# A change to a kernel

A Trainium2 kernel in raw Bass. Each change is traced through the code before it is run; then its result is given, and at the end why.

## The inputs

From the reference program:

~~~python
kernel_name = 'mk_macaron_d1_jaxref_r4_ead143'
_drawn_inputs = setup_inputs
def setup_inputs(seed: int=0):
    np.random.seed(seed)
    _w = jnp.asarray
    def _L0_attn_setup():
        import jax, jax.numpy as jnp
        import numpy as np
        B, T, D, H = (1, 1024, 256, 16)
        HD = D // H
        W_LOCAL = 64
        N_GLOBAL = 64
        key = jax.random.key(seed)
        ks = jax.random.split(key, 7)
        s = 0.02
        return {'hidden_states': jax.random.normal(ks[0], (B, T, D), dtype=jnp.float32), 'Wqkv': jax.random.normal(ks[1], (D, 3 * D), dtype=jnp.float32) * s, 'bqkv': jnp.zeros((3 * D,), dtype=jnp.float32), 'Wout': jax.random.normal(ks[2], (D, D), dtype=jnp.float32) * s, 'bout': jnp.zeros((D,), dtype=jnp.float32), 'Wg': jax.random.normal(ks[3], (D, 1), dtype=jnp.float32) * s, 'bg': jnp.zeros((1,), dtype=jnp.float32)}
    _L0_attn_in = _L0_attn_setup()
    def _L0_ffn_setup():
        import jax, jax.numpy as jnp
        import numpy as np
        import math
        EMBED_DIM = 256
        FFN_DIM = 1024
        N_EXPERTS = 8
        TOP_K = 2
        CAP_FACTOR = 1.25
        key = jax.random.key(seed)
        k0, k1, k2, k3 = jax.random.split(key, 4)
        B, S = (4, 512)
        x = jax.random.normal(k0, (B, S, EMBED_DIM), dtype=jnp.float32)
        Wr = jax.random.normal(k1, (EMBED_DIM, N_EXPERTS), dtype=jnp.float32) * 0.02
        W1 = jax.random.normal(k2, (N_EXPERTS, EMBED_DIM, FFN_DIM), dtype=jnp.float32) * 0.02
        W2 = jax.random.normal(k3, (N_EXPERTS, FFN_DIM, EMBED_DIM), dtype=jnp.float32) * 0.02
        return {'x': x, 'Wr': Wr, 'W1': W1, 'W2': W2}
    _L0_ffn_in = _L0_ffn_setup()
    _d = {'L0_attn_hidden_states': _L0_attn_in['hidden_states'], 'L0_attn_Wqkv': _L0_attn_in['Wqkv'], 'L0_attn_bqkv': _L0_attn_in['bqkv'], 'L0_attn_Wout': _L0_attn_in['Wout'], 'L0_attn_bout': _L0_attn_in['bout'], 'L0_attn_Wg': _L0_attn_in['Wg'], 'L0_attn_bg': _L0_attn_in['bg'], 'L0_ffn_Wr': _L0_ffn_in['Wr'], 'L0_ffn_W1': _L0_ffn_in['W1'], 'L0_ffn_W2': _L0_ffn_in['W2']}
    _x0 = _d['L0_attn_hidden_states']
    _d['L0_attn_hidden_states'] = jax.random.normal(jax.random.fold_in(jax.random.key(seed), 1), (4, 2048, 256), dtype=_x0.dtype)
    del _x0
    return _d
def setup_inputs(seed=0):
    import zlib
    import numpy as np
    out = dict(_drawn_inputs(seed))
    spreads = {'L0_attn_bqkv': (0.0, 0.1), 'L0_attn_bout': (0.0, 0.1)}
    factors = {'L0_attn_Wqkv': 6.934, 'L0_attn_Wg': 8.0}
    for name, (base, spread) in spreads.items():
        noise = np.random.default_rng([zlib.crc32(name.encode()), seed]).standard_normal(out[name].shape)
        drawn = base * np.exp(spread * noise) if base else spread * noise
        out[name] = jnp.asarray(drawn.astype(out[name].dtype))
    for name, factor in factors.items():
        out[name] = (out[name] * factor).astype(out[name].dtype)
    return out
~~~

## The kernel

This version passes the check below. Parts that the changes do not touch are left out, as marked.

~~~python
import concourse.bass as bass
from concourse import mybir
from contextlib import ExitStack
FP32, FP16, BF16, I32 = mybir.dt.float32, mybir.dt.float16, mybir.dt.bfloat16, mybir.dt.int32
ALU = mybir.AluOpType
ACT = mybir.ActivationFunctionType
AX = mybir.AxisListType
P = 128
BATCH, SEQ, D = 4, 2048, 256
TOK = BATCH * SEQ
HEADS, HD = 16, 16
PAIRS = HEADS // 2
WINDOW = 64
N_GLOBAL = 64
EXPERTS, FFN, TOP_K = 8, 1024, 2
CAP = -(-TOK * TOP_K * 5 // (4 * EXPERTS))
EPS = 1e-5
KD = D // P
KF = FFN // P
GROUP = 4
GTOK = GROUP * P
GROUPS = TOK // GTOK
SLOTS = 256
HALVES = SLOTS // P
TILES = (TOK * TOP_K + EXPERTS * (SLOTS - 1)) // SLOTS
FULL_TILES = TOK * TOP_K // SLOTS
# ... lines 27 to 36 left out
WORDS = 4
W_FFN = 32.0
# ... lines 39 to 43 left out
class Memory:
# ... lines 45 to 48 left out
    def sb(self, name, shape, dt=FP32):
        return self.ctx.enter_context(self.nc.sbuf_tensor(f"{self.phase}_{name}", shape, dt))
    def ps(self, name, shape=(P, 512), dt=FP32):
        return self.ctx.enter_context(self.nc.psum_tensor(f"{self.phase}_{name}", list(shape), dt))
    def sem(self, name):
        s = Memory.part.enter_context(self.nc.semaphore(f"{self.phase}_{name}"))
        self.semaphores.append(s)
        return s
    def lasting_sem(self, name):
        return self.ctx.enter_context(self.nc.semaphore(name))
class Chain:
    def __init__(self, eng, sem, base=0):
        self.eng, self.sem, self.base, self.n = eng, sem, base, 0
    def __call__(self, ins):
        self.n += 1
        ins.then_inc(self.sem, 1)
        self.eng.wait_ge(self.sem, self.base + self.n)
def constants(m):
    c = {}
    c["ident"] = m.sb("ident", [P, P])
# ... lines 69 to 78 left out
    c["in_use"] = m.sb("in_use", [1, TILES], I32)
    c["tail_of"] = m.sb("tail_of", [1, EXPERTS], I32)
    c["list_out"] = [m.lasting_sem(f"list_out{b}") for b in range(2)]
    for w in (1, 2):
        for name in (f"x_in{w}", f"added{w}"):
            c[name] = [[m.lasting_sem(f"{name}_{b}{h}") for h in range(HALVES)] for b in range(2)]
    c["w1"] = m.sb("w1", [P, EXPERTS, 2, KD * FFN], FP16)
# ... lines 86 to 102 left out
X_BUFS, XN_BUFS, W_BUFS, ROOT_BUFS = 4, 2, 3, 4
# ... lines 104 to 126 left out
def router_phase(nc, ctx, c, scratch, which, x_src, acc_d, weights, spent, cap=CAP):
# ... lines 128 to 130 left out
    two = range(2)
    x = [m.sb(f"x{b}", [P, GROUP, D]) for b in range(X_BUFS)]
    xn = [m.sb(f"xn{b}", [P, GROUP, D]) for b in range(XN_BUFS)]
    xnT = [m.sb(f"xnT{b}", [P, KD, GTOK]) for b in two]
    wr = m.sb("wr", [P, KD, EXPERTS])
    before = m.sb("before", [P, P], BF16)
# ... lines 137 to 158 left out
    psT = [m.ps(f"psT{k}") for k in range(KD)]
# ... lines 160 to 165 left out
    ordered, ORDER_LINKS = m.sem("ordered"), 3
    stats_ready, mean_ready, ve_ready, rstd_ready, shift_ready = (
        m.sem("stats_ready"), m.sem("mean_ready"), m.sem("ve_ready"), m.sem("rstd_ready"), m.sem("shift_ready"))
    xn_ready, turned, kept = m.sem("xn_ready"), m.sem("turned"), m.sem("kept")
# ... lines 170 to 225 left out
    with nc.Block() as block:
        @block.sync
        def _(sp):
# ... lines 229 to 243 left out
            def load_weights(n):
                w, e, parts = (weights["w1"], n // 2, KD) if n % 2 == 0 else (weights["w2"], n // 2, KF)
# ... lines 246 to 259 left out
            def fill_lists(name, done):
                for n in range(LIST_PAD // (P * SLOTS)):
                    sp.dma_start(scratch[name][n * P * SLOTS:(n + 1) * P * SLOTS, :].rearrange(
                        "(p s) e -> p s e", p=P), empty[:, :, :]).then_inc(done, 16)
                sp.dma_start(scratch[name][LIST_PAD:LIST_PAD + SLOTS, :].rearrange("(p s) e -> p s e", p=1),
                             empty[0:1, :, :]).then_inc(done, 16)
# ... lines 266 to 323 left out
        def _(pool):
# ... lines 325 to 344 left out
            for done in spent:
                pool.sem_clear(done)
# ... lines 347 to 372 left out
        def _(act):
            if not first_time:
# ... lines 375 to 378 left out
                act.activation(wout[:, 0, :, :], wout32[:, :, :], ACT.Copy, scale=W_ATT).then_inc(wout_hi, 1)
# ... lines 380 to 385 left out
            def normalise(g):
                b, n = g % XN_BUFS, g // XN_BUFS
                act.wait_ge(shift_ready, g + 1)
                if n > 0:
                    act.wait_ge(turned, g - XN_BUFS + 1)
                for j in range(GROUP):
                    ins = act.activation(xn[b][:, j, :], x[g % X_BUFS][:, j, :], ACT.Identity,
                                         scale=line[g % ROOT_BUFS][:, j, 0:1], bias=line[g % ROOT_BUFS][:, j, 1:2])
                ins.then_inc(xn_ready, 1)
            def keep(g):
                act.wait_ge(turned, g + 1)
# ... lines 397 to 401 left out
            def roots(g):
# ... lines 403 to 405 left out
                act.activation(root[g % 2][:, :], root[g % 2][:, :], ACT.Exp, scale=-0.5).then_inc(rstd_ready, 1)
# ... lines 407 to 409 left out
            def weights_high(n):
                act.wait_ge(w_in[n % W_BUFS], 16 * (n // W_BUFS) + 16)
                act.activation(w_parts[n % 2][:, n // 2, 0, :], w32[n % W_BUFS][:, :], ACT.Copy,
                               scale=W_FFN).then_inc(w_hi, 1)
# ... lines 414 to 428 left out
        def _(pe):
# ... lines 430 to 462 left out
            def turn(g):
# ... lines 464 to 468 left out
                for j in range(GROUP):
                    for k in range(KD):
                        ins = pe.transpose(psT[k][:, j * P:(j + 1) * P], xn[g % XN_BUFS][:, j, k * P:(k + 1) * P],
                                           c["ident"][:, :])
                ins.then_inc(turned, 1)
            def score(g):
# ... lines 475 to 479 left out
                for j in range(GROUP):
                    for k in range(KD):
                        ins = pe.matmul(psR[g % 2][:, j * EXPERTS:(j + 1) * EXPERTS],
                                        xnT[g % 2][:, k, j * P:(j + 1) * P],
                                        wr[:, k, :], start=(k == 0), stop=(k == KD - 1))
# ... lines 485 to 503 left out
            def copy_high(n):
# ... lines 505 to 507 left out
                for q in range(4):
                    ins = pe.matmul(psW[:, q, :], c["ident16"][:, :],
                                    w_parts[n % 2][:, n // 2, 0, q * FFN // 2:(q + 1) * FFN // 2], start=True, stop=True)
# ... lines 511 to 528 left out
        def _(dve):
            if not first_time:
                dve.wait_ge(wout_hi, 1)
                link = Chain(dve, bias_rows)
                link(dve.scalar_tensor_tensor(bout_lo[:, :], bout32[:, :], W_ATT, bout_hi[:, :],
                                              ALU.mult, ALU.subtract))
# ... lines 535 to 537 left out
                dve.scalar_tensor_tensor(wout[:, 1, :, :], wout32[:, :, :], W_ATT, wout[:, 0, :, :],
                                         ALU.mult, ALU.subtract).then_inc(wout_lo, 1)
# ... lines 540 to 543 left out
            def attention_low(g):
                dve.wait_ge(at_hi, g + 1)
                for k in range(KD):
                    ins = dve.tensor_tensor(atT[1][:, k, :], psA[k][:, :], atT[0][:, k, :], ALU.subtract)
# ... lines 548 to 556 left out
            def statistics(g):
# ... lines 558 to 566 left out
                dve.nop(nofuse=True)
# ... lines 568 to 584 left out
            def weights_low(n):
                dve.wait_ge(w_copied, n + 1)
                dve.scalar_tensor_tensor(w_parts[n % 2][:, n // 2, 1, :].rearrange("p (q n) -> p q n", q=4),
                                         w32[n % W_BUFS][:, :].rearrange("p (q n) -> p q n", q=4), W_FFN,
                                         psW[:, :, :], ALU.mult, ALU.subtract).then_inc(w_lo, 1)
            def choose(g):
# ... lines 591 to 594 left out
                for k in two:
# ... lines 596 to 598 left out
                    link(dve.tensor_tensor(below, of[:, :, :], wide(best[:, k, :]), ALU.subtract))
# ... lines 600 to 608 left out
                dve.tensor_tensor(ex[b][:, :, EXPERTS], best[:, 1, :], best[:, 0, :],
                                  ALU.subtract).then_inc(exp_in, 1)
# ... lines 611 to 660 left out
            link(dve.tensor_tensor(c["count"][:, :], run[:, :], c["base"][:, :], ALU.subtract))
# ... lines 662 to 664 left out
            link(dve.tensor_scalar(counts_i[:, :], count, float(SLOTS - 1), None, ALU.add))
            link(dve.tensor_scalar(counts_i[:, :], counts_i[:, :], SLOTS.bit_length() - 1, None,
# ... lines 667 to 669 left out
            link(dve.tensor_scalar(counts_i[:, :], counts_i[:, :], SLOTS.bit_length() - 1, None,
                                   ALU.arith_shift_right))
            link(dve.scalar_tensor_tensor(c["tail_of"][:, :], counts_i[:, :], float(SLOTS), c["base"][0:1, :],
# ... lines 673 to 681 left out
            link(dve.tensor_tensor(begin[:, :], tile[:, :], begin[:, :], ALU.subtract))
            link(dve.tensor_scalar(begin[:, :], begin[:, :], float(SLOTS), float(-LIST_PAD), ALU.mult, ALU.add))
# ... lines 684 to 688 left out
            link(dve.tensor_copy(c["in_use"][:, :], live[:, :]))
SEARCH_BITS = 31
SEARCH_LINKS = 5
def capacity_phase(nc, ctx, c, scratch, which, cap=CAP):
# ... lines 693 to 710 left out
    ps = m.ps("ps", [P, 512])
# ... lines 712 to 716 left out
    with nc.Block() as block:
        @block.gpsimd
        def _(pool):
            flag = pool.value_load(over_cap[0:1, 0:1], min_val=0, max_val=1)
            with pool.If(flag > 0):
# ... lines 722 to 736 left out
        def _(dve):
            flag = dve.value_load(over_cap[0:1, 0:1], min_val=0, max_val=1)
            with dve.If(flag > 0):
# ... lines 740 to 745 left out
                with dve.Fori(0, SEARCH_BITS) as i:
# ... lines 747 to 751 left out
                    t(dve.tensor_scalar(enough[:, :], ps[:, 0:1], float(cap), -1.0, ALU.is_ge, ALU.mult))
# ... lines 753 to 764 left out
                s(dve.tensor_scalar(room[:, :], ps[:, 0:1], -1.0, float(cap), ALU.mult, ALU.add))
                s(dve.tensor_tensor(room[:, :], room[:, :], ps[:, 1:2], ALU.subtract))
# ... lines 767 to 772 left out
        def _(pe):
            flag = pe.value_load(over_cap[0:1, 0:1], min_val=0, max_val=1)
            with pe.If(flag > 0):
                with pe.Fori(0, SEARCH_BITS) as i:
                    pe.wait_ge(rows_ready, i + 1)
                    pe.matmul(ps[:, 0:1], same[:, :], in_row[:, 0:1], start=True, stop=True).then_inc(sums_ready, 1)
                pe.wait_ge(rows_ready, SEARCH_BITS + 1)
                pe.matmul(ps[:, 0:1], same[:, :], in_row[:, 0:1], start=True, stop=True)
                pe.matmul(ps[:, 1:2], earlier[:, :], in_row[:, 1:2], start=True, stop=True).then_inc(sums_ready, 1)
        @block.sync
        def _(sp):
            flag = sp.value_load(over_cap[0:1, 0:1], min_val=0, max_val=1)
            with sp.If(flag > 0):
# ... lines 786 to 788 left out
                sp.wait_ge(entries_out, 16)
def ffn_phase(nc, ctx, c, scratch, which, x_src, acc_d):
    m = Memory(nc, ctx, f"ffn{which}")
    list_d = scratch[f"list{which}"]
    spare_rows = acc_d.shape[0] > TOK
    two = range(2)
    PAIRS_F = KF // 2
    wanted = [m.sb(f"wanted{b}", [P, HALVES, WORDS], I32) for b in two]
# ... lines 797 to 812 stand in the diff
    h_hi = [m.sem(f"h_hi{f}") for f in range(PAIRS_F)]
    h_lo = [m.sem(f"h_lo{f}") for f in range(PAIRS_F)]
    if not spare_rows:
        tail = m.sb("tail", [P, EXPERTS, HALVES, WORDS], I32)
        token = m.sb("token", [P, EXPERTS, HALVES])
        before = m.sb("before", [P, EXPERTS, HALVES])
        unused = m.sb("unused", [P, EXPERTS, HALVES])
        other = m.sb("other", [P, EXPERTS, HALVES])
        slot = m.sb("slot", [P, HALVES])
        number = m.sb("number", [P, SLOTS])
        under = [m.sb(f"under{b}", [P, HALVES, SLOTS], BF16) for b in two]
        one = m.sb("one", [P, 1], BF16)
        tail_in, tail_set, tail_out, counting = m.sem("tail_in"), m.sem("tail_set"), m.sem("tail_out"), m.sem("counting")
        under_ready, under_summed, tail_ready = m.sem("under_ready"), m.sem("under_summed"), m.sem("tail_ready")
    def tile_loop(eng, body, between=None):
        with eng.Fori(0, FULL_TILES // 2) as i:
            for b in two:
# ... lines 830 to 838 stand in the diff
        return list_d[bass.ds(first, SLOTS), :].rearrange("(h p) e -> p h e", p=P)
    def load_tails(eng, experts):
        for e in experts:
            eng.dma_start(tail[:, e, :, :], tail_rows(eng, e)).then_inc(tail_in, 16)
    def follows(n, by):
        return not isinstance(n, int) or n + by < TILES
    with nc.Block() as block:
        @block.sync
        def _(sp):
            def load_entries(dst, n, done):
                start = sp.value_load(c["start_of"][0:1, bass.ds(n, 1)], min_val=0, max_val=LIST_PAD)
                sp.dma_start(dst[:, :, :],
                             list_d[bass.ds(start, SLOTS), :].rearrange("(h p) e -> p h e", p=P)).then_inc(done, 16)
            def tile(n, i, b):
                if follows(n, 2):
                    sp.wait_ge(normal[b], i + 1)
                    load_entries(wanted[b], n + 2, wanted_in[b])
# ... lines 856 to 863 stand in the diff
                for e in range(EXPERTS):
                    sp.dma_start(tail_rows(sp, e), tail[:, e, :, :]).then_inc(tail_out, 16)
                sp.wait_ge(tail_out, 16 * EXPERTS)
            tile_loop(sp, tile)
        @block.gpsimd
# ... lines 869 to 875 stand in the diff
                        out=x[b][:, h, :], out_offset=None, in_=x_src[:, :],
                        in_offset=bass.IndirectOffsetOnAxis(ap=source[b][:, h:h + 1], axis=0)
                    ).then_inc(x_in[b][h], 16)
            def tile(n, i, b):
                if follows(n, 2):
                    gather(i + 1, b)
                pool.wait_ge(y_ready[b], i + 1)
                pool.wait_ge(entry_in[b], 16 * i + 16)
                for h in two:
                    pool.wait_ge(added[1 - b][h], 16 * (i + b))
                pool.nop(nofuse=True)
# ... lines 887 to 889 left out
                        out_offset=bass.IndirectOffsetOnAxis(ap=entry[b][:, h, 0:1], axis=0)
                    ).then_inc(added[b][h], 16)
                if isinstance(n, int):
                    landed(n)
            def landed(n):
                for t in (n - 1, n):
                    for h in two:
                        pool.wait_ge(added[t % 2][h], 16 * (t // 2 + 1))
# ... lines 898 to 903 stand in the diff
                pool.iota(number[:, :], pattern=[[1, SLOTS]], base=0, channel_multiplier=0,
                          allow_small_or_imprecise_dtypes=True).then_inc(tail_set, 1)
                pool.memset(one[:, :], 1.0).then_inc(tail_set, 1)
            for b in two:
                gather(0, b)
# ... lines 909 to 930 stand in the diff
                    for f in two:
                        col = (2 * f2 + f) * P
# ... lines 933 to 944 stand in the diff
                        if h == 0 and f % 2 == 0:
                            pe.wait_ge(h_hi[f // 2], n + 1)
                            pe.wait_ge(h_lo[f // 2], n + 1)
                        for wh, hh in terms:
                            ins = pe.matmul(psY[b][:, h * D:(h + 1) * D], hT[b][hh][:, f, h * P:(h + 1) * P],
                                            w2[:, wh, f * D:(f + 1) * D],
                                            start=(f == 0 and (wh, hh) == terms[0]),
                                            stop=(f == KF - 1 and (wh, hh) == terms[-1]))
                ins.then_inc(summed[b], 1)
            def count_under():
                pe.wait_ge(tail_set, 3)
                for e in range(EXPERTS):
                    pe.wait_ge(under_ready, e + 1)
                    for n in two:
                        for h in two:
                            ins = pe.matmul(psY[1][:, e * HALVES + n:e * HALVES + n + 1],
                                            under[e % 2][:, h, n * P:(n + 1) * P], one[:, :],
                                            start=(h == 0), stop=(h == 1))
                    ins.then_inc(under_summed, 1)
            def stir(times):
# ... lines 965 to 971 stand in the diff
            tile_loop(pe, tile)
        @block.scalar
        def _(act):
            if not spare_rows:
                load_tails(act, range(EXPERTS // 2, EXPERTS))
# ... lines 977 to 992 stand in the diff
                    act.activation(hT[b][0][:, 2 * f2:2 * f2 + 2, :].rearrange("p f n -> p (f n)"),
# ... lines 994 to 1001 stand in the diff
                    act.wait_ge(added[b][h], 16 * i)
                for h in two:
                    ins = act.activation(y[b][:, h, :], psY[b][:, h * D:(h + 1) * D], ACT.Copy,
                                         scale=entry[b][:, h, 1:2].bitcast(FP32))
# ... lines 1006 to 1012 stand in the diff
            def sources(i, b):
                dve.wait_ge(wanted_in[b], 16 * i + 16)
                for h in two:
                    dve.wait_ge(x_in[b][h], 16 * i)
# ... lines 1017 to 1026 stand in the diff
                    dve.scalar_tensor_tensor(
# ... lines 1028 to 1035 stand in the diff
                link = Chain(dve, counting)
                dve.wait_ge(tail_set, 3)
                dve.wait_ge(tail_in, 16 * EXPERTS)
                link(dve.tensor_copy(token[:, :, :], tail[:, :, :, 0]))
                link(dve.tensor_tensor(before[:, :, :], token[:, :, :],
                                       slot[:, :].unsqueeze(1).to_broadcast([P, EXPERTS, HALVES]), ALU.subtract))
                dve.tensor_scalar(unused[:, :, :], token[:, :, :], float(TOK), None, ALU.is_ge)
                for e in range(EXPERTS):
# ... lines 1044 to 1050 left out
                link(dve.tensor_tensor(other[:, :, :], psY[1][:, 0:EXPERTS * HALVES].rearrange(
                    "p (e h) -> p e h", e=EXPERTS), slot[:, :].unsqueeze(1).to_broadcast([P, EXPERTS, HALVES]), ALU.add))
                link(dve.tensor_tensor(other[:, :, :], other[:, :, :], token[:, :, :], ALU.subtract))
# ... lines 1054 to 1057 left out
            tokens_lo(0, 0)
# ... lines 1059 to 1061 left out
def qkv_phase(nc, ctx, c, scratch, weights, spent):
    m = Memory(nc, ctx, "qkv")
    two = range(2)
    NG = 3 * D + 1
    W_COLUMNS = ((0, D, W_ATT), (D, 2 * D, W_ATT * SCORE_SCALE), (2 * D, NG, W_ATT))
    x = [m.sb(f"x{b}", [P, GROUP, D]) for b in two]
    xn = [m.sb(f"xn{b}", [P, GROUP, D]) for b in two]
    xT = [[m.sb(f"xT{b}{h}", [P, KD, GTOK], FP16) for h in two] for b in two]
# ... lines 1070 to 1073 left out
    shift = [m.sb(f"shift{b}", [P, GROUP]) for b in two]
    w32 = m.sb("w32", [P, KD, NG])
    w = m.sb("w", [P, 2, KD, NG + 1], FP16)
    bias_qk = m.sb("bias_qk", [P, 4])
    bias_v = m.sb("bias_v", [P, D])
    bias_g = m.sb("bias_g", [P, 1])
    qk = [m.sb(f"qk{b}", [P, 4, 2, GTOK], FP16) for b in two]
    v32 = [m.sb(f"v32{b}", [P, GROUP, D]) for b in two]
    vrow = [m.sb(f"vrow{b}", [P, GROUP, VROW], FP16) for b in two]
    z = [m.sb(f"z{b}", [P, GROUP]) for b in two]
    gate = [m.sb(f"gate{b}", [P, GROUP, 2]) for b in two]
    psT = [m.ps(f"psT{k}") for k in range(KD)]
    psQ = [m.ps(f"psQ{k}") for k in two]
    psV = [m.ps(f"psV{k}") for k in range(GROUP)]
    def both(name):
        return [m.sem(f"{name}{b}") for b in two]
    stats_ready, mean_ready, z_ready, gate_there = (
        both("stats_ready"), both("mean_ready"), both("z_ready"), both("gate_there"))
    w_in, w_hi, w_lo, consts, chain = m.sem("w_in"), m.sem("w_hi"), m.sem("w_lo"), m.sem("consts"), m.sem("chain")
    x_in, ve_ready, rstd_ready, shift_ready, xn_ready = (
        both("x_in"), both("ve_ready"), both("rstd_ready"), both("shift_ready"), both("xn_ready"))
    turned, xT_hi, xT_lo = both("turned"), both("xT_hi"), both("xT_lo")
    qk_sum, qk_hi, qk_lo = both("qk_sum"), both("qk_hi"), both("qk_lo")
    qk_out, v_out, gate_out = both("qk_out"), both("v_out"), both("gate_out")
    v_sum, v_ready, v_hi, v_rows = both("v_sum"), both("v_ready"), both("v_hi"), both("v_rows")
    exp_ready, gate_ready = both("exp_ready"), both("gate_ready")
# ... lines 1100 to 1103 left out
    with nc.Block() as block:
        @block.sync
        def _(sp):
            sp.dma_start(w32[:, :, 0:3 * D], weights["wqkv"].rearrange("(k p) n -> p k n", p=P)).then_inc(w_in, 16)
            sp.dma_start(w32[:, :, 3 * D:NG], weights["wg"].rearrange("(k p) n -> p k n", p=P),
                         allow_slow_non_contiguous=True).then_inc(w_in, 16)
            sp.dma_start(bias_qk[:, :], weights["bqkv"][0:2 * D].rearrange("(c p) -> p c", p=P),
                         allow_slow_non_contiguous=True).then_inc(w_in, 16)
            sp.dma_start(bias_v[:, :], weights["bqkv"][2 * D:3 * D].partition_broadcast(P)).then_inc(w_in, 16)
# ... lines 1113 to 1117 left out
            def store(i, s):
# ... lines 1119 to 1121 left out
                for half in two:
                    rows = scratch["qs" if half == 0 else "ks"].rearrange("(r p h) t -> r p h t", h=2, p=P)
                    first = tok if half == 0 else padded
                    for r in range(KD):
# ... lines 1126 to 1145 left out
        def _(pool):
# ... lines 1147 to 1160 left out
            def split_values(i, s):
# ... lines 1162 to 1164 left out
                pool.nop(nofuse=True)
                for part in two:
                    for j in range(GROUP):
# ... lines 1168 to 1172 left out
                        else:
                            ins = pool.tensor_tensor(lo, v, hi, ALU.subtract)
# ... lines 1175 to 1178 left out
            def step(i, s):
                if group_exists(i, s + 2):
                    root(i, s + 2)
                if s == -1:
                    for done in spent:
                        pool.sem_clear(done)
# ... lines 1185 to 1188 left out
        def _(act):
            act.wait_ge(w_in, 80)
            for lo, hi, scale in W_COLUMNS:
                ins = act.activation(w[:, 0, :, lo:hi], w32[:, :, lo:hi], ACT.Copy, scale=scale)
            ins.then_inc(w_hi, 1)
            def normalise(i, s):
                i, b = group_turn(i, s)
                act.wait_ge(shift_ready[b], i + 1)
                act.wait_ge(turned[b], i)
                for j in range(GROUP):
                    ins = act.activation(xn[b][:, j, :], x[b][:, j, :], ACT.Identity,
                                         scale=rstd[b][:, j:j + 1], bias=shift[b][:, j:j + 1])
                ins.then_inc(xn_ready[b], 1)
            def high(i, s):
                i, b = group_turn(i, s)
                act.wait_ge(turned[b], i + 1)
                for k in range(KD):
                    ins = act.activation(xT[b][0][:, k, :], psT[k][:, :], ACT.Copy)
                ins.then_inc(xT_hi[b], 1)
            def queries_keys(i, s):
                i, b = group_turn(i, s)
                act.wait_ge(qk_out[b], 64 * i)
                for n in range(4):
                    act.wait_ge(qk_sum[n % 2], 4 * i + 2 * b + n // 2 + 1)
                    act.activation(qk[b][:, n, 0, :], psQ[n % 2][:, :], ACT.Identity,
                                   bias=bias_qk[:, n:n + 1]).then_inc(qk_hi[n % 2], 1)
            def gates(i, s):
                i, b = group_turn(i, s)
                act.wait_ge(v_ready[b], i + 1)
                for j in range(GROUP):
                    ins = act.activation(z[b][:, j:j + 1], psV[j][:, D:D + 1], ACT.Exp, scale=-1.0,
                                         bias=bias_g[:, :])
# ... lines 1221 to 1232 left out
        def _(pe):
            pe.wait_ge(w_lo, 1)
            terms = ((0, 0), (0, 1), (1, 0))
            def turn(i, s):
                i, b = group_turn(i, s)
                pe.wait_ge(xn_ready[b], i + 1)
                pe.wait_ge(xT_lo[1 - b], i + b)
                for j in range(GROUP):
                    for k in range(KD):
                        ins = pe.transpose(psT[k][:, j * P:(j + 1) * P], xn[b][:, j, k * P:(k + 1) * P],
                                           c["ident"][:, :])
                ins.then_inc(turned[b], 1)
            def queries_keys(i, s):
                i, b = group_turn(i, s)
                pe.wait_ge(xT_lo[b], i + 1)
                for n in range(4):
                    pe.wait_ge(qk_lo[n % 2], 4 * i + 2 * b + n // 2)
                    for k in range(KD):
                        for wh, xh in terms:
                            ins = pe.matmul(psQ[n % 2][:, :], w[:, wh, k, n * P:(n + 1) * P], xT[b][xh][:, k, :],
                                            start=(k == 0 and (wh, xh) == terms[0]),
                                            stop=(k == KD - 1 and (wh, xh) == terms[-1]))
                    ins.then_inc(qk_sum[n % 2], 1)
            def values(i, s):
                i, b = group_turn(i, s)
                pe.wait_ge(exp_ready[1 - b], i + b)
                for j in range(GROUP):
                    for k in range(KD):
                        for wh, xh in terms:
                            ins = pe.matmul(psV[j][:, 0:D + 1], xT[b][xh][:, k, j * P:(j + 1) * P],
                                            w[:, wh, k, 2 * D:NG],
                                            start=(k == 0 and (wh, xh) == terms[0]),
                                            stop=(k == KD - 1 and (wh, xh) == terms[-1]))
# ... lines 1266 to 1275 left out
        def _(dve):
            def weights_low():
                dve.wait_ge(w_hi, 1)
                for lo, hi, scale in W_COLUMNS:
                    ins = dve.scalar_tensor_tensor(w[:, 1, :, lo:hi], w32[:, :, lo:hi], scale, w[:, 0, :, lo:hi],
                                                   ALU.mult, ALU.subtract)
# ... lines 1282 to 1292 left out
            def variance(i, s):
                i, b = group_turn(i, s)
                dve.wait_ge(stats_ready[b], i + 1)
                dve.nop(nofuse=True)
# ... lines 1297 to 1302 left out
            def shifts(i, s):
                i, b = group_turn(i, s)
                dve.wait_ge(rstd_ready[b], i + 1)
                dve.scalar_tensor_tensor(shift[b][:, :], mv[b][:, :, 0], -1.0, rstd[b][:, :],
                                         ALU.mult, ALU.mult).then_inc(shift_ready[b], 1)
            def low(i, s):
                i, b = group_turn(i, s)
                dve.wait_ge(xT_hi[b], i + 1)
                for k in range(KD):
                    ins = dve.tensor_tensor(xT[b][1][:, k, :], psT[k][:, :], xT[b][0][:, k, :], ALU.subtract)
                ins.then_inc(xT_lo[b], 1)
            def queries_keys(i, s, chunks):
                i, b = group_turn(i, s)
                for n in chunks:
                    dve.wait_ge(qk_hi[n % 2], 4 * i + 2 * b + n // 2 + 1)
                    dve.scalar_tensor_tensor(qk[b][:, n, 1, :], psQ[n % 2][:, :], bias_qk[:, n:n + 1],
                                             qk[b][:, n, 0, :], ALU.add, ALU.subtract).then_inc(qk_lo[n % 2], 1)
            def values(i, s):
# ... lines 1321 to 1323 left out
                for j in range(GROUP):
                    ins = dve.tensor_tensor(v32[b][:, j, :], psV[j][:, 0:D], bias_v[:, :], ALU.add)
# ... lines 1326 to 1356 left out
def attention_phase(nc, ctx, c, scratch, spent):
    m = Memory(nc, ctx, "att")
    two, four = range(2), range(4)
# ... lines 1360 to 1376 left out
    shift = [m.sb(f"shift{b}", [P, 2, 2]) for b in two]
# ... lines 1378 to 1383 left out
    parts = [m.sb(f"parts{b}", [P, 4, 2, HD]) for b in two]
    out = [m.sb(f"out{b}", [P, TILES_S, 2, 2, 2, HD]) for b in two]
    psS = m.ps("psS", [P, 4, 512])
    psT = [m.ps(f"psT{b}", [P, 4, P]) for b in two]
    psO = [m.ps(f"psO{b}", [P, 512]) for b in two]
    GLOBAL = 2 * LOCAL
    def both(name):
        return [m.sem(f"{name}{b}") for b in two]
# ... lines 1392 to 1396 left out
    scored, exped, used = each("scored"), each("exped"), each("used")
    peaked, lowered, exped_g = both("peaked"), both("lowered"), both("exped_g")
    inverted, shared = both("inverted"), both("shared")
    turned, kept, split, p_hi = both("turned"), both("kept"), both("split"), m.sem("p_hi")
# ... lines 1401 to 1439 left out
    with nc.Block() as block:
        @block.gpsimd
        def _(pool):
# ... lines 1443 to 1449 left out
            for done in spent:
                pool.sem_clear(done)
            def split_high(i, s):
# ... lines 1453 to 1456 left out
                pool.wait_ge(used[s % 4], use(i, s, 4))
# ... lines 1458 to 1461 left out
                pool.tensor_tensor(probT[s % 4][1][:, :, :].rearrange("p k n -> p (k n)"), prob32[b][:, :],
                                   probT[s % 4][0][:, :, :].rearrange("p k n -> p (k n)"),
                                   ALU.subtract).then_inc(split[BY_POOL], 1)
# ... lines 1465 to 1482 left out
        def _(sp):
# ... lines 1484 to 1547 left out
            def turn_over(i, new_batch):
                for b in two:
# ... lines 1550 to 1553 left out
                    sp.wait_ge(used[3], use(i, DUOS_S * (b + 1) - 1, 4) + 1)
# ... lines 1555 to 1568 left out
        def _(pe):
# ... lines 1570 to 1588 left out
            def turn(i, s):
# ... lines 1590 to 1599 left out
                pe.transpose(psT[b][:, 3, :], probG[s // 2 % 2][:, b, :, :].rearrange("p u n -> p (u n)"),
                             c["ident"][:, :]).then_inc(turned[b], 1)
            def values(i, s):
# ... lines 1603 to 1609 left out
                pe.wait_ge(split[by(s)], split_so_far(i, s) + 1)
# ... lines 1611 to 1625 left out
                ins.then_inc(used[s % 4], 1)
# ... lines 1627 to 1638 left out
        def _(act):
            def keep(i, s):
                i, s = duo(i, s)
                b, n = s % 2, split_so_far(i, s)
                act.wait_ge(turned[b], use(i, s, 2) + 1)
                if by(s) == BY_DVE:
                    act.wait_ge(used[s % 4], use(i, s, 4))
                    dst = probT[s % 4][0][:, :, :].rearrange("p k n -> p (k n)")
                else:
                    if reused(i, s):
                        act.wait_ge(split[BY_POOL], n - 1)
                    dst = prob32[sum(by(m) == BY_POOL for m in range(s)) % 2][:, :]
                act.activation(dst, psT[b][:, :, :].rearrange("p k n -> p (k n)"), ACT.Copy).then_inc(kept[by(s)], 1)
            def exps(i, s):
# ... lines 1653 to 1655 left out
                if reused(i, s):
                    act.wait_ge(turned[s % 2], use(i, s, 2) - 1)
                for u in two:
                    ins = act.activation(prob[bank][:, u * LOCAL:(u + 1) * LOCAL], psS[:, bank, u * LOCAL:(u + 1) * LOCAL], ACT.Exp,
                                         bias=shift[s // 2 % 2][:, s % 2, u:u + 1])
# ... lines 1661 to 1684 left out
        def _(dve):
# ... lines 1686 to 1708 left out
            def lower_global(i, s):
# ... lines 1710 to 1712 left out
                if reused(i, s):
                    dve.wait_ge(turned[0], use(i, s, 2) - 1)
                dve.tensor_tensor(probG[b][:, :, :, :], scores_global(s),
                                  peak[b][:, :, :].unsqueeze(3).to_broadcast([P, 2, 2, N_GLOBAL]),
                                  ALU.subtract).then_inc(lowered[b], 1)
            def low(i, s):
                i, s = duo(i, s)
                dve.wait_ge(kept[BY_DVE], split_so_far(i, s) + 1)
                dve.tensor_tensor(probT[s % 4][1][:, :, :].rearrange("p k n -> p (k n)"),
                                  psT[s % 2][:, :, :].rearrange("p k n -> p (k n)"),
                                  probT[s % 4][0][:, :, :].rearrange("p k n -> p (k n)"),
                                  ALU.subtract).then_inc(split[BY_DVE], 1)
# ... lines 1725 to 1731 left out
            def invert(i, s):
                _, _, b, n, sums = bank_of(i, s)
                dve.wait_ge(used[s % 4], n + 1)
# ... lines 1735 to 1767 left out
def macaron(nc, x, wqkv, bqkv, wout, bout, wg, bg, wr, w1, w2, out):
# ... lines 1769 to 1782 left out
    with ExitStack() as ctx:
# ... lines 1784 to 1794 left out
        used = list(Memory.semaphores)
# ... lines 1796 to 1799 left out
        used = list(Memory.semaphores)
# ... lines 1801 to 1804 left out
        used = list(Memory.semaphores)
# ... lines 1806 to 1826 left out
~~~

## The check

Each version is built for the chip and then run in the instruction-level simulator with its race detector on. The run must end, and the outputs must be finite and agree with the reference within bounds. A version can fail by a data race, a semaphore race, a deadlock, NaN or inf, wrong values, a read of memory that it has not written, or a refusal by the build. The simulator fills memory that was never written with NaN and refuses most reads of bytes that still belong to an earlier tile.

## Change 1, to the kernel above

~~~diff
--- before.py
+++ after.py
@@ -797,16 +797,17 @@
     source = [m.sb(f"source{b}", [P, HALVES], I32) for b in two]
     entry = [m.sb(f"entry{b}", [P, HALVES, WORDS], I32) for b in two]
     x = [m.sb(f"x{b}", [P, HALVES, D]) for b in two]
-    xT = [[m.sb(f"xT{b}{h}", [P, KD, SLOTS], FP16) for h in two] for b in two]
+    xn = [m.sb(f"xn{b}", [P, HALVES, D]) for b in two]
+    parts = [m.sb(f"parts{b}", [P, HALVES, 2, D], FP16) for b in two]
+    xT = [m.sb(f"xT{b}", [P, 2, KD, SLOTS], FP16) for b in two]
     hT = [[m.sb(f"hT{b}{h}", [P, KF, SLOTS], FP16) for h in two] for b in two]
     y = [m.sb(f"y{b}", [P, HALVES, D]) for b in two]
-    psT = m.ps("psT")
     psH = [m.ps(f"psH{f}") for f in range(PAIRS_F)]
     psY = [m.ps(f"psY{b}") for b in two]
     def both(name):
         return [m.sem(f"{name}{b}") for b in two]
     wanted_in, source_ready, normal = both("wanted_in"), both("source_ready"), both("normal")
-    entry_in, turned, xT_hi, xT_lo = both("entry_in"), both("turned"), both("xT_hi"), both("xT_lo")
+    entry_in, split, turned = both("entry_in"), both("split"), both("turned")
     summed, y_ready = both("summed"), both("y_ready")
     x_in, added = c[f"x_in{which}"], c[f"added{which}"]
     hidden = [m.sem(f"hidden{f}") for f in range(PAIRS_F)]
@@ -830,9 +831,10 @@
                 body(2 * i + b, i, b)
         if between is not None:
             between()
-        for n in range(FULL_TILES, TILES):
-            used = eng.value_load(c["in_use"][0:1, n:n + 1], min_val=0, max_val=1)
-            with eng.If(used > 0):
+        with ExitStack() as nested:
+            for n in range(FULL_TILES, TILES):
+                used = eng.value_load(c["in_use"][0:1, n:n + 1], min_val=0, max_val=1)
+                nested.enter_context(eng.If(used > 0))
                 body(n, n // 2, n % 2)
     def tail_rows(eng, e):
         first = eng.value_load(c["tail_of"][0:1, e:e + 1], min_val=0, max_val=LIST_PAD)
@@ -856,8 +858,19 @@
                 for h in two:
                     sp.wait_ge(added[b][h], 16 * i)
                 load_entries(entry[b], n, entry_in[b])
+                if follows(n, 1):
+                    turn_tokens(i + b, 1 - b, n)
+            def turn_tokens(i, b, done):
+                sp.wait_ge(split[b], i + 1)
+                sp.wait_ge(hidden[PAIRS_F - 1], done)
+                sp.nop(nofuse=True)
+                for h in two:
+                    sp.dma_start_transpose(
+                        xT[b][:, :, :, h * P:(h + 1) * P].rearrange("p a k n -> p (a k) n"),
+                        parts[b][:, h, :, :].rearrange("p a d -> p (a d)")).then_inc(turned[b], 16)
             for b in two:
                 load_entries(wanted[b], b, wanted_in[b])
+            turn_tokens(0, 0, 0)
             if not spare_rows:
                 load_tails(sp, range(EXPERTS // 2))
                 sp.wait_ge(tail_ready, 1)
@@ -869,7 +882,7 @@
         def _(pool):
             def gather(i, b):
                 pool.wait_ge(source_ready[b], i + 1)
-                pool.wait_ge(turned[b], i)
+                pool.wait_ge(normal[b], i)
                 pool.nop(nofuse=True)
                 for h in two:
                     pool.indirect_dma_start(
@@ -898,6 +911,8 @@
                 for t in range(n + 1, min(n + 3, TILES)):
                     for h in two:
                         pool.wait_ge(x_in[t % 2][h], 16 * (t // 2 + 1))
+                if n + 1 < TILES:
+                    pool.wait_ge(turned[(n + 1) % 2], 32 * ((n + 1) // 2 + 1))
             if not spare_rows:
                 pool.iota(slot[:, :], pattern=[[P, HALVES]], base=0, channel_multiplier=1,
                           allow_small_or_imprecise_dtypes=True).then_inc(tail_set, 1)
@@ -909,22 +924,12 @@
             tile_loop(pool, tile, lambda: landed(FULL_TILES - 1))
         @block.tensor
         def _(pe):
-            def turn_tokens(i, b):
-                pe.wait_ge(normal[b], i + 1)
-                pe.wait_ge(xT_hi[1 - b], i + b)
-                pe.wait_ge(xT_lo[1 - b], i + b)
-                for k in range(KD):
-                    for h in two:
-                        ins = pe.transpose(psT[:, k * SLOTS + h * P:k * SLOTS + (h + 1) * P],
-                                           x[b][:, h, k * P:(k + 1) * P], c["ident"][:, :])
-                ins.then_inc(turned[b], 1)
             def tile(n, i, b):
                 e = pe.value_load(c["expert_of"][0:1, bass.ds(n, 1)], min_val=0, max_val=EXPERTS - 1)
                 w1 = c["w1"][:, bass.ds(e, 1), :, :].rearrange("p a h n -> p (a h) n")
                 w2 = c["w2"][:, bass.ds(e, 1), :, :].rearrange("p a h n -> p (a h) n")
                 terms = ((0, 0), (0, 1), (1, 0))
-                pe.wait_ge(xT_hi[b], i + 1)
-                pe.wait_ge(xT_lo[b], i + 1)
+                pe.wait_ge(turned[b], 32 * i + 32)
                 for f2 in range(PAIRS_F):
                     pe.wait_ge(h_hi[f2], n)
                     pe.wait_ge(h_lo[f2], n)
@@ -933,12 +938,10 @@
                         for k in range(KD):
                             for wh, xh in terms:
                                 ins = pe.matmul(psH[f2][:, f * SLOTS:(f + 1) * SLOTS],
-                                                w1[:, wh, k * FFN + col:k * FFN + col + P], xT[b][xh][:, k, :],
+                                                w1[:, wh, k * FFN + col:k * FFN + col + P], xT[b][:, xh, k, :],
                                                 start=(k == 0 and (wh, xh) == terms[0]),
                                                 stop=(k == KD - 1 and (wh, xh) == terms[-1]))
                     ins.then_inc(hidden[f2], 1)
-                if follows(n, 1):
-                    turn_tokens(i + b, 1 - b)
                 pe.wait_ge(y_ready[b], i)
                 for h in two:
                     for f in range(KF):
@@ -965,7 +968,6 @@
                 for _ in range(times):
                     pe.matmul(psH[0][:, :], c["w1"][:, 0, 0, 0:P], c["w1"][:, 0, 0, 0:2 * SLOTS], start=True, stop=True)
             stir(STIR_FFN)
-            turn_tokens(0, 0)
             if not spare_rows:
                 count_under()
             stir(STIR)
@@ -977,16 +979,13 @@
             def normalise(i, b, h):
                 if h == 0:
                     act.wait_ge(wanted_in[b], 16 * i + 16)
+                    act.wait_ge(turned[b], 32 * i)
                 act.wait_ge(x_in[b][h], 16 * i + 16)
-                ins = act.activation(x[b][:, h, :], x[b][:, h, :], ACT.Identity,
-                                     scale=wanted[b][:, h, 2:3].bitcast(FP32),
-                                     bias=wanted[b][:, h, 3:4].bitcast(FP32))
+                scale, shift = wanted[b][:, h, 2:3].bitcast(FP32), wanted[b][:, h, 3:4].bitcast(FP32)
+                act.activation(parts[b][:, h, 0, :], x[b][:, h, :], ACT.Identity, scale=scale, bias=shift)
+                ins = act.activation(xn[b][:, h, :], x[b][:, h, :], ACT.Identity, scale=scale, bias=shift)
                 if h == 1:
                     ins.then_inc(normal[b], 1)
-            def tokens_hi(i, b):
-                act.wait_ge(turned[b], i + 1)
-                act.activation(xT[b][0][:, :, :].rearrange("p k n -> p (k n)"), psT[:, :],
-                               ACT.Copy).then_inc(xT_hi[b], 1)
             def tile(n, i, b):
                 for f2 in range(PAIRS_F):
                     act.wait_ge(hidden[f2], n + 1)
@@ -994,8 +993,6 @@
                                    psH[f2][:, :], ACT.Relu).then_inc(h_hi[f2], 1)
                     if f2 < 2 and follows(n, 1):
                         normalise(i + b, 1 - b, f2)
-                if follows(n, 1):
-                    tokens_hi(i + b, 1 - b)
                 act.wait_ge(summed[b], i + 1)
                 act.wait_ge(entry_in[b], 16 * i + 16)
                 for h in two:
@@ -1006,7 +1003,6 @@
                 ins.then_inc(y_ready[b], 1)
             for h in two:
                 normalise(0, 0, h)
-            tokens_hi(0, 0)
             tile_loop(act, tile)
         @block.vector
         def _(dve):
@@ -1017,10 +1013,9 @@
                 dve.tensor_scalar(source[b][:, :], wanted[b][:, :, 0], TOK - 1, None,
                                   ALU.bitwise_and).then_inc(source_ready[b], 1)
             def tokens_lo(i, b):
-                dve.wait_ge(xT_hi[b], i + 1)
-                dve.tensor_tensor(xT[b][1][:, :, :].rearrange("p k n -> p (k n)"), psT[:, :],
-                                  xT[b][0][:, :, :].rearrange("p k n -> p (k n)"),
-                                  ALU.subtract).then_inc(xT_lo[b], 1)
+                dve.wait_ge(normal[b], i + 1)
+                dve.tensor_tensor(parts[b][:, :, 1, :], xn[b][:, :, :], parts[b][:, :, 0, :],
+                                  ALU.subtract).then_inc(split[b], 1)
             def tile(n, i, b):
                 for f2 in range(PAIRS_F):
                     dve.wait_ge(h_hi[f2], n + 1)
@@ -1028,8 +1023,8 @@
                         hT[b][1][:, 2 * f2:2 * f2 + 2, :].rearrange("p f n -> p (f n)"), psH[f2][:, :], 0.0,
                         hT[b][0][:, 2 * f2:2 * f2 + 2, :].rearrange("p f n -> p (f n)"),
                         ALU.max, ALU.subtract).then_inc(h_lo[f2], 1)
-                if follows(n, 1):
-                    tokens_lo(i + b, 1 - b)
+                    if f2 == 1 and follows(n, 1):
+                        tokens_lo(i + b, 1 - b)
                 if follows(n, 2):
                     sources(i + 1, b)
             def fill_tails():
~~~

### Trace

1. Hunks in order.
 - Buffers: `xn` (2 x [P,2,256] fp32) and `parts` (2 x [P,2,2,256] fp16) are new. `xT` becomes 2 x [P,2,2,256] fp16. PSUM `psT` goes, as do `xT_hi` and `xT_lo`; `split` arrives.
 - `tile_loop`: the Ifs of tiles 64..70 become nested.
 - SP: `turn_tokens` issues two `dma_start_transpose` per tile on `turned[b]`, 16 each.
 - Pool: `gather` waits on `normal[b]`; `landed` also waits on `turned`.
 - PE: its `turn_tokens` is removed; `tile` waits `turned[b] >= 32*i+32`.
 - ACT: `normalise` writes `parts[..0..]` and `xn`, with a wait on `turned[b]`; `tokens_hi` goes.
 - DVE: `tokens_lo` writes `parts[..1..]` from `xn`, after `f2 == 1`.

2. Shapes of the transpose. The source `parts[b][:, h, :, :]` as `p (a d)` is [128, 512], contiguous. The destination is `xT[b][:, :, :, h*P:(h+1)*P]`, with a-stride 512 and k-stride 256, so `(a k)` merges (2*256 = 512) into [128, 4, 128]. Source column a*256 + k*128 + p goes to block 2a+k, partition p. The matmul reads `xT[b][:, xh, k, :]` with contraction index k*128+p, matching w1's column block k. The slot index is h*128+n, as before. The layout is right.

3. Is the operand legal? The Trainium skill's page on DMA asks of the transpose an HWDGE issuer, an SBUF destination, 2-byte elements, a partition dim that is a multiple of 16 and 32-byte alignment. SP issues it, fp16 is 2 bytes, there are 128 partitions, and h*128*2 = 256 bytes of offset is aligned. No cast or accumulate takes part. Whether the builder takes this 3-D output is not shown by any printed line; nothing printed forbids it.

4. Two transposing streams? The same page warns that transposes on different streams corrupt each other. Both transposes here come from SP, and no other transpose DMA is printed in this phase. Pool's gathers are plain indirect DMAs. One stream remains.

5. Values of `turned[b]`. Each tile adds 2 x 16 = 32. PE at tile 0 waits 32, tile 1 waits 32 on the other semaphore, and tile 2 waits 64. Could a later DMA's early increments fill the count? The next pair on `turned[b]` needs `split[b] >= i+2`, which needs `normal[b] >= i+2`, which needs ACT past `act.wait_ge(turned[b], 32 * (i+1))`. The earlier pair has therefore fully landed. Only full totals are waited on, so no ambiguity arises.

6. Is `xT` free before being rewritten? In tile n, SP turns tile n+1 into `xT[1-b]`, last read by tile n-1. `sp.wait_ge(hidden[PAIRS_F - 1], done)` with done = n means `hidden[3]` has counted tiles 0..n-1. Matmuls complete in order, so all psH matmuls of tile n-1 have read `xT`. At n = 0 the value 0 is right, since `xT[1]` has no earlier reader. For tile 64, issued in tile 63, done is 63, covering tile 62, the last user of `xT[0]`. Correct.

7. `parts` and `xn`. ACT writes them for index i after `turned[b] >= 32*i`, placed at h == 0, before both halves. That count implies the DMAs read `parts` and, through `split`, that DVE read `xn`. DVE reads after `normal[b] >= i+1`, attached to ACT's last activation; ACT is strict FIFO, and the `parts` write precedes it. The DMA waits `split[b] >= i+1`, which follows both writers. Every byte of [P,2,2,256] is written: part 0 by ACT for both h, part 1 by the one `tensor_tensor`. No unwritten read appears.

8. `x` and `wanted`. PE no longer reads `x`, so the new last reader is ACT. `gather(i, b)` waits `normal[b] >= i`: tile 2 (i=1) waits 1, hence tile 0's normalisation. SP reloads `wanted[b]` after `normal[b] >= i+1`; both activations of h = 1 precede it. Closed.

9. Removed waits on PE. Its former turning also ordered PE behind DVE. `count_under` leaves sums in `psY[1]`, read by DVE. Tile 1 on PE writes `psY[1]` after `turned[1] >= 32`, which comes from `tokens_lo` inside DVE's tile 0, and also after `h_lo` of tile 0. Both stand after the tail filling if that comes before the DVE tile loop, which `sp.wait_ge(tail_ready, 1)` needs for progress. Tile 0 uses psH and `psY[0]` only.

10. Startup: can SP block? `turn_tokens(0, 0, 0)` now stands before `load_tails(sp, range(EXPERTS // 2))` and waits `split[0] >= 1`. DVE's fill waits `tail_in` 128, half from SP. If DVE ran `fill_tails()` before `tokens_lo(0, 0)`, this would be a cycle. The call is in left-out lines. The 4 lines 1054 to 1057 must hold the end of the fill, including the `tail_ready` increment, and what starts `sources`; the 3 lines 1059 to 1061 after `tokens_lo(0, 0)` hold `tile_loop` and leave room for the guarded call. The old PE order, `turn_tokens(0, 0)` and then `count_under()`, agrees with tokens first. Printed evidence favours no cycle, without proving it.

11. Steady-state progress. PE tile n needs SP's turn in tile n-1, which needs `split` from DVE tile n-1 after f2 = 1, which needs ACT's normalise after its relus 0 and 1 of tile n-1. ACT needs `x_in` for tile n, gathered in Pool's tile n-2 from DVE's `sources` at the end of tile n-2. SP's tile n-1 loads `entry` before the turn, so ACT's `entry_in` wait is fed. SP's wait on `added[b] >= 16*i` is for tile n-2. All arrows point backwards.

12. The ends. FULL_TILES = 64 and TILES = 18424 // 256 = 71, so 7 nested Ifs. The tiles in use form a prefix, so nesting selects the same bodies; the ExitStack closes each If at the end. `landed(63)` waits `turned[0] >= 32*33 = 1056`; tile 64 is index 32 of buffer 0, 33 pairs, exactly 1056. For n = 70, no `follows(n, 1)` and no wait. Prefetched transposes thus land before the phase ends and its semaphores are cleared.

13. Arithmetic. hi is fp16 of the same fp32 affine, lo is `xn` minus hi in fp16, as before. `tensor_tensor` has matching [P,2,256] operands, all in SBUF. SBUF grows by 4 KiB + 4 KiB; the printed `x`, `hT` and `y` total about 24 KiB beside weights, less than the qkv phase's printed buffers. PSUM drops to 6 banks.

14. Weighing. No certain fault was found. The riskiest new access is SP's transpose into `xT[1-b]` while PE works, closed by `sp.wait_ge(hidden[PAIRS_F - 1], done)`. What remains open is the startup order in left-out DVE lines and the builder's view of the 3-D transpose and nested Ifs. The forecast is that the version passes.

Verdict before the run: it passes the check (chance of passing: 77 in 100).

### Result

The version passed the check.

## Why change 1 passed

A near version failed with a semaphore race:

~~~text
SemaphoreRace: The program ends on core 0 but no engine of the core is ordered after these semaphore increments. Wait for each on core 0 before the program ends (a plain Pool drain also waits for Pool's own DMAs):
  semaphore $222 ffn2_turned0: SP (I-17941) (incremented it to 1104), SP (I-17942) (incremented it to 1120)
~~~

From that version to this one:

~~~diff
--- before.py
+++ after.py
@@ -864,4 +864,5 @@
                 sp.wait_ge(split[b], i + 1)
                 sp.wait_ge(hidden[PAIRS_F - 1], done)
+                sp.nop(nofuse=True)
                 for h in two:
                     sp.dma_start_transpose(
@@ -911,4 +912,6 @@
                     for h in two:
                         pool.wait_ge(x_in[t % 2][h], 16 * (t // 2 + 1))
+                if n + 1 < TILES:
+                    pool.wait_ge(turned[(n + 1) % 2], 32 * ((n + 1) // 2 + 1))
             if not spare_rows:
                 pool.iota(slot[:, :], pattern=[[P, HALVES]], base=0, channel_multiplier=1,
~~~

The easiest place to break is the end of the prefetch. In tile n, SP turns tile n+1, and the `If` of tile n+1 may not be taken. No PE tile then waits for those transposes.

The near version's run shows this. Its message names `ffn2_turned0`, raised by SP to 1104 and 1120. 1120 is 35 pairs of 32, so the last pair belongs to index 34 of buffer 0, tile 68. Likely tile 67 was the last one in use. The rule comes from the message: some engine must be ordered after each of these DMA increments before the program ends.

In the passing version Pool closes it with `pool.wait_ge(turned[(n + 1) % 2], 32 * ((n + 1) // 2 + 1))`. For n = 67 that is 32 * 35 = 1120 on `turned[0]`. The call `landed(FULL_TILES - 1)` covers the case where no extra tile is used, with 32 * 33 = 1056. `if n + 1 < TILES` leaves out tile 71, which is never turned. The message does not bear on the added `sp.nop(nofuse=True)`; its effect alone is not run.

Inside the loop, `sp.wait_ge(hidden[PAIRS_F - 1], done)` guards `xT`, and `act.wait_ge(turned[b], 32 * i)` guards `parts` and keeps successive pairs on one semaphore apart.

On a chip. No chip run of this version is shown, and a pass in the simulator leaves that open.

The trace in hindsight. The forecast was right. Step 12 decided it: it took `landed(63)` to 1056, found the wait absent only where no next tile exists, and concluded that prefetched transposes land before the phase ends. Steps 5 to 8 closed the reuse of `xT`, `parts`, `xn` and `x`, and their numbers recount correctly. Step 10 rested on left-out DVE lines and a guess at startup order; the run settles that this order does not deadlock. It also settles that the build takes the transpose's 3-D destination and the nested Ifs.

To carry over. When a prefetch becomes a DMA with its own semaphore and the tile it serves may be skipped, check that some engine waits for the last prefetch's full count on every exit, including the exit where no optional tile runs.
